# A change to a kernel

A Trainium2 kernel in raw Bass. Each change is traced through the code before it is run; then its result is given, and at the end why.

## The inputs

From the reference program:

~~~python
kernel_name = 'mk_prb_d1_jaxref_r4_b4ee80'
~~~

The reference program's inputs, by name, type and shape:

~~~text
L0_attn_x: float32 [2, 2048, 256]
L0_attn_Wq: float32 [256, 256]
L0_attn_Wk: float32 [256, 256]
L0_attn_Wv: float32 [256, 256]
L0_attn_Wo: float32 [256, 256]
L0_attn_bo: float32 [256]
L0_ffn_router_w: float32 [8, 256]
L0_ffn_expert_w1: float32 [8, 1024, 256]
L0_ffn_expert_w2: float32 [8, 256, 1024]
~~~

## The kernel

This version passes the check below. Parts that the changes do not touch are left out, as marked.

~~~python
from contextlib import ExitStack
import concourse.bass as bass
from concourse import mybir
ALU = mybir.AluOpType
ACT = mybir.ActivationFunctionType
F32 = mybir.dt.float32
F16 = mybir.dt.float16
I32 = mybir.dt.int32
AX = mybir.AxisListType.X
P = 128
B, SEQ, D = 2, 2048, 256
TOK = B * SEQ
NT = TOK // P
NW = SEQ // P
HEADS, LH, DH = 16, 4, 16
GD = (HEADS - LH) * DH
LD = LH * DH
KC = D // P
E, F, TOPK = 8, 1024, 2
FC = F // P
G = 2 * P
NG = (TOK * TOPK + E * (G - 1)) // G
NB = G // P * NG
PAD = P
BIG = 3.0e38
XS, WS, HS, AS = 256.0, 64.0, 16.0, 64.0
QS = 16.0
UN_XW, UN_AW, UN_HW = 1 / (XS * WS), 1 / (AS * WS), 1 / (HS * WS)
# ... lines 29 to 36 stand in the diff
        def sb(name, shape, dt=F32):
            return ctx.enter_context(nc.sbuf_tensor(name, shape, dt))
        def sem(name):
            return ctx.enter_context(nc.semaphore(name))
        def pair(name, shape, dt=F32):
            return [sb(f"{name}{b}", shape, dt) for b in range(2)]
        xn_rows = nc.dram_tensor("xn_rows", (TOK + PAD, D), F32).ap()
        w1h, w1l = sb("w1h", [P, E * KC * F], F16), sb("w1l", [P, E * KC * F], F16)
        w2h, w2l = sb("w2h", [P, E * FC * D], F16), sb("w2l", [P, E * FC * D], F16)
# ... lines 46 to 52 stand in the diff
        bias = sb("bias", [P, D])
        minus_half = sb("minus_half", [P, 1])
        scores = sb("scores", [P, NT, E])
        xin, xn, xb = pair("xin", [P, D]), pair("xn", [P, D]), pair("xb", [P, D])
        stats, mv = pair("stats", [P, 6]), pair("mv", [P, 2])
        veps, rstd = pair("veps", [P, 1]), pair("rstd", [P, 1])
        xth, xtl = pair("xth", [P, D], F16), pair("xtl", [P, D], F16)
        low_row = sb("low_row", [P, LH + 1])
        qm, qt, kt = pair("qm", [P, P], F16), pair("qt", [P, P], F16), pair("kt", [P, 2, 2 * P], F16)
        val = [pair(f"val{b}_", [P, VC]) for b in range(2)]
        qmax, qsum, qrec = pair("qmax", [P, 12]), pair("qsum", [P, 12]), pair("qrec", [P, 12])
# ... lines 64 to 77 stand in the diff
            for m in shape:
                n *= m
            flat = t[:].rearrange("p a b -> p (a b)") if len(t.shape) == 3 else (
                t[:].rearrange("p a b c -> p (a b c)") if len(t.shape) == 4 else t[:])
            if dt is F16:
                ap = flat[:, off:off + n // 2].bitcast(F16)
            else:
                ap = flat[:, off:off + n]
                if dt is not F32:
                    ap = ap.bitcast(dt)
            names = "abcd"[:len(shape)]
            if len(shape) == 1:
                return ap
            return ap.rearrange(f"p ({' '.join(names)}) -> p {' '.join(names)}",
                                **{c: m for c, m in zip(names[:-1], shape[:-1])})
        small = spare[1]
        c0 = 0
        sm = {}
        for name, shape, dt in (("m1", (NT,), F32), ("m2", (NT,), F32), ("pm", (NT,), F32), ("ed", (NT,), F32),
                                ("dn", (NT,), F32), ("val", (NT, TOPK, 2), F32), ("rk", (NT, TOPK), F32),
                                ("ri", (NT, TOPK), I32), ("rp", (NT, TOPK), I32),
                                ("pos", (NT * TOPK,), F32), ("blk", (NT * TOPK,), F32), ("order", (E,), F32),
                                ("one", (NT,), F32), ("pcol", (1,), F32), ("tok", (NT,), F32), ("jiota", (NG,), F32)):
            n = 1
            for m in shape:
                n *= m
            sm[name] = view(small, c0, *shape, dt=dt)
# ... lines 105 to 115 stand in the diff
        x_loaded = [sem(f"x_loaded{b}") for b in range(2)]
        xn_stored = [sem(f"xn_stored{b}") for b in range(2)]
# ... lines 118 to 131 stand in the diff
                    jobs.append((lambda n, k=k, m=m, c=c: wqk[n][:, k, m, :, c, :],
                                 wsrc[name][:, k, 0:LD].rearrange("p (h e) -> p h e", e=DH)))
        with nc.Block() as block:
            @block.sync
# ... lines 136 to 143 stand in the diff
                    sp.dma_start(stage[m][:], w[0:P, :]).then_inc(w_loaded[m], 16)
                sp.wait_ge(zeroed, 1)
                sp.dma_start(xn_rows[TOK:TOK + PAD, :], zero_rows).then_inc(padded, 16)
                sp.dma_start(out[TOK:TOK + PAD, :], zero_rows).then_inc(padded, 16)
                sp.wait_ge(got_c, 16)
                sp.wait_ge(padded, 32)
            @block.gpsimd
            def _(pool):
                pool.memset(ident[:], 0.0).then_inc(pool_const, 1)
                pool.memset(causal[:, 0:2 * P], 0.0).then_inc(pool_const, 1)
                pool.memset(causal[:, 2 * P:3 * P], BIG).then_inc(pool_const, 1)
# ... lines 155 to 167 stand in the diff
                        pool.affine_select(out=v, in_=v, compare_op=ALU.is_ge, fill=0.0, base=base,
                                           pattern=[[sign, width // DH], [0, DH]],
                                           channel_multiplier=mult).then_inc(pool_const, 1)
                        step += 1
                for base, mult, sign in ((-DH, 1, -32), (31, -1, 32)):
                    pool.wait_ge(pool_const, step)
                    pool.affine_select(out=low_row[:, 0:LH], in_=low_row[:, 0:LH], compare_op=ALU.is_ge, fill=0.0,
                                       base=base, pattern=[[sign, LH]], channel_multiplier=mult).then_inc(pool_const, 1)
                    step += 1
                pool.memset(sm["one"], 1.0)
                for name, pattern, base, mult in (("order", [-1, E], E, 0), ("jiota", [1, NG], 0, 0),
                                                  ("pcol", [0, 1], 0, 1), ("tok", [P, NT], -TOK, 1)):
                    ins = pool.iota(sm[name], pattern=[pattern], base=base, channel_multiplier=mult,
                                    allow_small_or_imprecise_dtypes=True)
                ins.then_inc(pool_const, 1)
                pool.wait_ge(s["veps_in"], 1)
# ... lines 184 to 201 stand in the diff
                dve.wait_ge(s["stats_in"], 1)
                dve.bn_aggr(mv[0][:], stats[0][:]).then_inc(s["aggregated"], 1)
                dve.wait_ge(s["aggregated"], 1)
                dve.tensor_scalar(veps[0][:], mv[0][:, 1:2], 1e-5, None, ALU.add).then_inc(s["veps_in"], 1)
                dve.wait_ge(s["rstd_in"], 1)
                dve.tensor_scalar(xn[0][:], xin[0][:], mv[0][:, 0:1], rstd[0][:], ALU.subtract,
                                  ALU.mult).then_inc(s["xn_in"], 1)
                for c, (dst, src) in enumerate(jobs):
# ... lines 210 to 217 stand in the diff
        def stepper(eng, name, first):
            value = eng.alloc_register(name)
            eng.reg_mov(value, first)
            def wait(semaphore, written_out=None):
                if written_out is not None:
                    eng.wait_ge(semaphore, written_out)
                else:
                    eng.wait_ge(semaphore, value)
                    eng.reg_add(value, value, 1)
            return wait
        class Step:
            def __init__(self, eng, i, b, u=None):
                self.eng, self.i, self.b, self.u = eng, i, b, i % 2 if u is None else u
            def has(self, off):
                return not isinstance(self.i, int) or 0 <= 2 * self.i + self.b + off < NT
            def last(self, n):
                return isinstance(self.i, int) and 2 * self.i + self.b == NT + n
            def row(self, off):
                return (self.b + off) % 2
            def window(self, off):
                return self.i + (self.b + off) // 2
            def odd(self, off):
                return (self.u + (self.b + off) // 2) % 2
            def own(self, off):
                return slice(self.odd(off) * P, (self.odd(off) + 1) * P)
            def first_row(self, off):
                return (self.row(off) * NW + self.window(off)) * P
            def wait(self, semaphore, off):
                c = self.b + off + 1
                if isinstance(self.i, int):
                    if 2 * self.i + c > 0:
                        self.eng.wait_ge(semaphore, 2 * self.i + c)
                else:
                    self.eng.wait_ge(semaphore, 2 * self.i + c)
# ... lines 252 to 267 left out
        def three(pe, dst, lhs, rhs, chunks):
            terms = [(k, a, c) for k in chunks for a, c in ((0, 0), (0, 1), (1, 0))]
            for n, (k, a, c) in enumerate(terms):
                ins = pe.matmul(dst, lhs(a, k), rhs(c, k), start=(n == 0), stop=(n == len(terms) - 1))
            return ins
        b_xnt, b_tok0, b_tok1, b_s, b_ctx, b_att, b_out = bank[0], bank[1], bank[2], bank[3:5], bank[5], bank[6], bank[7]
        TE = NT * E
        eq, oh1, oh2, rest = (view(ss, c * TE, NT, E) for c in range(4))
        rank, prod = view(spare[0], 0, NT, E), view(spare[0], TE, NT, E)
# ... lines 277 to 293 left out
        routed, rconst = sem("routed"), sem("rconst")
        gate_exp, counted, mapped = sem("gate_exp"), sem("counted"), sem("mapped")
        both_in, val_in, hot_in = sem("both_in"), sem("val_in"), sem("hot_in")
        vals_in, vals2_in, hot_used = sem("vals_in"), sem("vals2_in"), sem("hot_used")
        zeros_in = sem("zeros_in")
        def route_constants(pool):
            pool.wait_ge(s["att_ps"], NT)
# ... lines 301 to 307 left out
            pool.affine_select(out=tri, in_=tri, compare_op=ALU.is_gt, fill=0.0, base=0,
                               pattern=[[1, P]], channel_multiplier=-1).then_inc(rconst, 1)
        def route_values(pool):
            val = sm["val"].rearrange("p t c v -> p (t c) v")
            pool.wait_ge(val_in, 1)
            with pool.Fori(0, NT * TOPK // CH // MB) as i:
                for m in range(MB):
# ... lines 315 to 317 left out
                    pool.tensor_tensor(blk_vals[m][:, 0, :, :], onehot_blk[m][:, 0:1, :].to_broadcast([P, 2, NB]),
                                       val[:, col, :].rearrange("p c v -> p (c v)").unsqueeze(2)
                                       .to_broadcast([P, 2, NB]), ALU.mult).then_inc(vals_in, 1)
        def route_act(act):
            act.wait_ge(gate_exp, 1)
            act.activation(sm["ed"], sm["dn"], ACT.Exp).then_inc(gate_exp, 1)
            val = sm["val"].rearrange("p t c v -> p (t c) v")
            act.wait_ge(val_in, 1)
            with act.Fori(0, NT * TOPK // CH // MB) as i:
                for m in range(MB):
# ... lines 328 to 330 left out
                    for v in range(2):
                        ins = act.activation(blk_vals[m][:, 1, v, :], onehot_blk[m][:, 1, :], ACT.Copy,
                                             scale=val[:, col, v])
                    ins.then_inc(vals2_in, 1)
# ... lines 335 to 341 left out
        def route_tables(pe):
            pe.wait_ge(zeros_in, 1)
            pe.matmul(bank[2][:, 0:2 * NB], zeros[:, 0:P], zeros, start=True, stop=False, skip_group_check=True)
            with pe.Fori(0, NT * TOPK // CH // MB) as i:
                for m in range(MB):
                    pe.wait_ge(vals_in, MB * i + m + 1)
                    pe.wait_ge(vals2_in, MB * i + m + 1)
                    for c in range(CH):
                        ins = pe.matmul(bank[2][:, 0:2 * NB], onehot_pos[m][:, c, :],
# ... lines 351 to 364 left out
        def route_top2(dve):
# ... lines 366 to 376 left out
            dve.tensor_tensor(both, oh1, oh2, ALU.add).then_inc(both_in, 1)
            dve.tensor_tensor(sm["dn"], sm["m2"], sm["m1"], ALU.subtract).then_inc(gate_exp, 1)
        def route_slots(dve):
            dve.wait_ge(s["att_ps"], NT)
# ... lines 381 to 386 left out
            dve.tensor_copy(sm["val"][:, :, :, 0], sm["tok"].unsqueeze(2).to_broadcast([P, NT, TOPK])).then_inc(val_in, 1)
# ... lines 388 to 411 left out
        def route_onehots(dve):
            with dve.Fori(0, NT * TOPK // CH // MB) as i:
                for m in range(MB):
# ... lines 415 to 418 left out
                    dve.tensor_tensor(onehot_pos[m], pos_iota.unsqueeze(1).to_broadcast([P, CH, P]),
                                      sm["pos"][:, cols].unsqueeze(2).to_broadcast([P, CH, P]),
# ... lines 421 to 424 left out
            then(dve, dve.tensor_tensor(cmp, incb.unsqueeze(1).to_broadcast([P, NG, E]),
                                   sm["jiota"].unsqueeze(2).to_broadcast([P, NG, E]), ALU.is_le))
            then(dve, dve.tensor_reduce(ta[:, 0:NG], cmp, AX, ALU.add))
# ... lines 428 to 431 left out
            then(dve, dve.tensor_scalar(tb, table[:, 0, :], 0.0, sm["pcol"], ALU.is_equal, ALU.mult))
            then(dve, dve.scalar_tensor_tensor(out=slot_row, in0=table[:, 0, :], scalar=float(TOK), in1=tb,
                                          op0=ALU.add, op1=ALU.add))
        with nc.Block() as block:
            @block.sync
            def _(sp):
                def load_x(t, off):
                    sp.dma_start(xin[t.row(off)][:], x[DS(t.first_row(off), P), :]).then_inc(x_loaded[t.row(off)], 16)
                def load_weights(t, off):
                    m, w = t.row(off), (w1c, w2c)[t.row(off)]
                    sp.dma_start(stage[m][:], w[DS(t.window(off) * P, P), :]).then_inc(w_loaded[m], 16)
                def store_xn(t, off):
                    b = t.row(off)
                    t.wait(s["xn_in"], off)
                    sp.dma_start(xn_rows[DS(t.first_row(off), P), :], xn[b][:]).then_inc(xn_stored[b], 16)
                def step(t):
                    if t.has(-3):
                        b = t.row(-3)
                        t.wait(s["res_in"], -3)
                        sp.dma_start(out[DS(t.first_row(-3), P), :], res[b][:]).then_inc(res_stored[b], 16)
                    if t.has(-2):
                        b = t.row(-2)
                        t.wait(s["res_in"], -4)
                        sp.dma_start(xb[b][:], x[DS(t.first_row(-2), P), :]).then_inc(xb_loaded[b], 16)
# ... lines 456 to 462 left out
                first = Step(sp, 0, 0)
                store_xn(first, 0)
                load_x(first, 2)
                steps(sp, step)
                for b in range(2):
                    sp.wait_ge(xn_stored[b], 16 * NW)
                    sp.wait_ge(res_stored[b], 16 * NW)
            @block.gpsimd
            def _(pool):
                wait_hi = tile_stepper(pool, "hi_value", 0)
                def step(t):
                    if t.has(-1):
                        b = t.row(-1)
                        t.wait(s["kexp_in"], -1)
                        pool.tensor_tensor(ke[b][:, 0:GD], ke[b][:, 0:GD], krelu[b][:], ALU.add).then_inc(s["ke_in"], 1)
                    if t.has(1):
# ... lines 479 to 484 stand in the diff
                        if t.last(1):
                            route_constants(pool)
                        t.wait_dma(xb_loaded, -2)
                        pool.tensor_tensor(xb[b][:], xb[b][:], bias[:], ALU.add).then_inc(s["xb_in"], 1)
                    if t.has(0):
# ... lines 490 to 492 left out
                        pool.tensor_scalar(stage[m][:], stage[m][:], WS, 1.0, ALU.mult, ALU.mult).then_inc(s["stage_up"], 1)
                        t.wait(s["stage_up"], 0)
                        pool.tensor_tensor(lo[:, DS(t.window(0) * F, F)], stage[m][:], hi[:, DS(t.window(0) * F, F)],
                                           ALU.subtract).then_inc(s["stage_lo"], 1)
# ... lines 497 to 500 left out
                steps(pool, step)
                route_values(pool)
            @block.scalar
            def _(act):
                def step(t):
                    if t.has(0):
                        b = t.row(0)
                        t.wait(s["xnt"], 0)
                        t.wait(s["tok1"], -2)
                        act.activation(xth[b][:], b_xnt[:, 0:D], ACT.Copy, scale=XS).then_inc(s["xth_in"], 1)
                        hi = (w1h, w2h)[b]
# ... lines 512 to 522 stand in the diff
                            t.wait(s[f"negmax{half}"], -1)
                            t.wait(s["rrec_in"], -3)
                            for h in range(2 * half, 2 * half + 2):
                                ins = act.activation(ss[:, h, :], ss[:, h, :], ACT.Exp, scale=-1.0,
                                                     bias=negmax[b][:, h:h + 1], accum_out=rsum[b][:, h:h + 1])
# ... lines 528 to 536 stand in the diff
                        t.wait(s["qt_in"], -2)
                        act.activation(qm[b][:], b_xnt[:, D:D + P], ACT.Copy,
                                       scale=low_row[:, LH:LH + 1]).then_inc(s["qm_in"], 1)
                        t.wait(s["head3"], -2)
                        act.activation(kt[b][:, 0, t.own(0)], b_xnt[:, D + P:D + 2 * P], ACT.Copy,
                                       scale=QS * UN_XW).then_inc(s["kh_in"], 1)
                        t.wait(s["qsub_in"], 0)
                        act.activation(qs[b][:, 0:GD], qs[b][:, 0:GD], ACT.Exp, scale=UN_XW).then_inc(s["qexp_in"], 1)
                    if t.has(-1):
                        t.wait(s["pt_ps"], -1)
                        t.wait(s["att_ps"], -2)
                        act.activation(pt[:, 2:4, :, :], b_s[1][:].rearrange("p (h c n) -> p h c n", h=2, c=2),
                                       ACT.Copy).then_inc(s["ptb_in"], 1)
                    if t.has(0):
                        b = t.row(0)
                        t.wait(s["ctx_ps"], -2)
                        act.activation(ke[b][:, 0:GD], b_tok0[:, CK:CK + GD], ACT.Relu, scale=-UN_XW)\
                            .then_inc(s["kneg_in"], 1)
                        t.wait(s["ke_in"], -2)
                        act.activation(krelu[b][:], b_tok0[:, CK:CK + GD], ACT.Relu, scale=UN_XW)
                        act.activation(scores[:, DS(b * NW + t.window(0), 1), :], b_tok0[:, CR:CR + E], ACT.Copy,
                                       scale=UN_XW).then_inc(s["tok0_read"], 1)
                        t.wait(s["kneg_in"], 0)
                        act.activation(ke[b][:, 0:GD], ke[b][:, 0:GD], ACT.Exp, scale=-1.0).then_inc(s["kexp_in"], 1)
# ... lines 561 to 580 stand in the diff
                        t.wait(s["kt_in"], -1)
                        for k in range(KC):
                            ins = pe.transpose(b_xnt[:, k * P:(k + 1) * P], xn[b][:, k * P:(k + 1) * P], ident[:])
                        ins.then_inc(s["xnt"], 1)
                    if t.has(-1):
                        t.wait(s["kt_in"], -1)
# ... lines 587 to 615 stand in the diff
                        t.wait(s["qgt_in"], -2)
                        for g in range(2):
                            ins = pe.transpose(b_ctx[:, g * P:(g + 1) * P], qs[b][:, g * P:(g + 1) * P], ident[:])
                        ins.then_inc(s["qgt_ps"], 1)
                        t.wait(s["ke_in"], -1)
                        t.wait(s["v_in"], -1)
# ... lines 622 to 639 stand in the diff
                        t.wait(s["tok0_read"], -1)
                        xt = (xth[b], xtl[b])
                        lhs = lambda a, k: xt[a][:, k * P:(k + 1) * P]
                        three(pe, b_tok0[:, 0:CV], lhs, lambda c, k: wtok[c][:, k, 0:CV],
                              range(KC)).then_inc(s["tok0"], 1)
                        for m in range(2):
                            ins = three(pe, b_xnt[:, D + m * P:D + (m + 1) * P],
                                        lambda a, k: wqk[a][:, k, m, :, :, :].rearrange("p h c e -> p (h c e)"),
                                        lambda c, k: xt[c][:, k * P:(k + 1) * P], range(KC))
                        ins.then_inc(s["qk"], 1)
                    if t.has(-1):
                        for half in range(2):
                            t.wait(s[f"prob{half}"], -1)
                            for h in range(2 * half, 2 * half + 2):
                                for c in range(2):
                                    c0 = (h % 2) * 2 * P + c * P
                                    ins = pe.transpose(b_s[half][:, c0:c0 + P], ss[:, h, c * P:(c + 1) * P], ident[:])
                        ins.then_inc(s["pt_ps"], 1)
                    if t.has(0):
                        t.wait(s["v_in"], -1)
                        t.wait(s["new_in"], -1)
                        three(pe, b_tok1[:, 0:D], lhs, lambda c, k: wtok[c][:, k, CV:NTOKC],
                              range(KC)).then_inc(s["tok1"], 1)
                def step_or_route(t):
                    step(t)
# ... lines 665 to 669 left out
            def _(dve):
                def spread(ap, n):
                    return ap.unsqueeze(len(ap.shape)).to_broadcast([*ap.shape, n])
                def heads(ap):
                    return ap.rearrange("p (h e) -> p h e", e=DH)
# ... lines 675 to 680 left out
                def variance_of(t, off):
# ... lines 682 to 685 left out
                    dve.tensor_scalar(veps[b][:], mv[b][:, 1:2], 1e-5, None, ALU.add).then_inc(s["veps_in"], 1)
                def normed(t, off):
# ... lines 688 to 691 left out
                    dve.tensor_scalar(xn[b][:], xin[b][:], mv[b][:, 0:1], rstd[b][:], ALU.subtract,
                                      ALU.mult).then_inc(s["xn_in"], 1)
                def masked(t, half):
                    wait_scores[half](s[f"head{2 * half + 1}"], t)
                    mask = causal[:, 0:2 * P] if t.odd(-1) else causal[:, P:3 * P]
                    for h in (2 * half, 2 * half + 1):
                        c0 = (h % 2) * 2 * P
                        ins = dve.tensor_tensor_reduce(ss[:, h, :], b_s[half][:, c0:c0 + 2 * P], mask,
                                                       DH ** -0.5 / QS ** 2, BIG, ALU.add, ALU.min,
                                                       negmax[t.row(-1)][:, h:h + 1])
                    ins.then_inc(s[f"negmax{half}"], 1)
                def step(t):
                    if t.has(-3):
                        b = t.row(-3)
                        t.wait(s["pr_ps"], -3)
                        t.wait(s["xb_in"], -3)
                        t.wait_dma(res_stored, -5)
                        dve.scalar_tensor_tensor(out=res[b][:], in0=b_out[:, D:2 * D], scalar=UN_AW, in1=xb[b][:],
                                                 op0=ALU.mult, op1=ALU.add).then_inc(s["res_in"], 1)
                    if t.has(0):
                        b = t.row(0)
                        t.wait(s["xth_in"], 0)
                        dve.scalar_tensor_tensor(out=xtl[b][:], in0=b_xnt[:, 0:D], scalar=XS, in1=xth[b][:],
                                                 op0=ALU.mult, op1=ALU.subtract).then_inc(s["xtl_in"], 1)
                    if t.has(1):
                        mean_of(t, 1)
                    if t.has(1):
                        variance_of(t, 1)
                    if t.has(-1):
                        t.wait(s["pt_ps"], -2)
                        masked(t, 0)
# ... lines 723 to 735 stand in the diff
                        t.wait(s["ctx_ps"], -1)
# ... lines 737 to 754 stand in the diff
                    if t.has(-1):
                        b = t.row(-1)
                        t.wait(s["den_in"], -1)
                        dve.reciprocal(rden[b][:], den[b][:]).then_inc(s["rden_in"], 1)
                    if t.has(0):
                        b = t.row(0)
                        t.wait(s["tok0"], 0)
                        dve.tensor_reduce(qmax[b][:], heads(b_tok0[:, CQ:CQ + GD]), AX, ALU.max).then_inc(s["qmax_in"], 1)
                    if t.has(-1):
                        b = t.row(-1)
                        t.wait(s["rden_in"], -1)
                        dve.tensor_tensor(qgt[b][:].rearrange("p g (u n) -> p g u n", u=2),
                                          b_ctx[:, 0:D].rearrange("p (g u n) -> p g u n", g=2, u=2),
                                          spread(rden[b][:], P // 2), ALU.mult).then_inc(s["qgt_in"], 1)
                    if t.has(0):
# ... lines 770 to 772 left out
                        dve.tensor_tensor(heads(qs[b][:, 0:GD]), heads(b_tok0[:, CQ:CQ + GD]), spread(qmax[b][:], DH),
                                          ALU.subtract).then_inc(s["qsub_in"], 1)
# ... lines 775 to 778 left out
                    if t.has(0):
# ... lines 780 to 782 left out
                        dve.scalar_tensor_tensor(out=qt[b][:], in0=b_xnt[:, D:D + P], scalar=-QS * UN_XW, in1=qm[b][:],
                                                 op0=ALU.mult, op1=ALU.subtract).then_inc(s["qt_in"], 1)
                        dve.scalar_tensor_tensor(out=kt[b][:, 1, t.own(0)], in0=b_xnt[:, D + P:D + 2 * P],
                                                 scalar=QS * UN_XW, in1=kt[b][:, 0, t.own(0)],
                                                 op0=ALU.mult, op1=ALU.subtract).then_inc(s["kt_in"], 1)
                    if t.has(-1):
                        t.wait(s["pt_ps"], -1)
                        t.wait(s["att_ps"], -2)
                        dve.tensor_copy(pt[:, 0:2, :, :], b_s[0][:].rearrange("p (h c n) -> p h c n", h=2, c=2))\
                           .then_inc(s["pta_in"], 1)
                    if t.has(0):
                        b = t.row(0)
                        t.wait(s["qexp_in"], 0)
                        dve.tensor_reduce(qsum[b][:], heads(qs[b][:, 0:GD]), AX, ALU.add).then_inc(s["qsum_in"], 1)
                        t.wait(s["qsum_in"], 0)
                        dve.reciprocal(qrec[b][:], qsum[b][:]).then_inc(s["qrec_in"], 1)
                        t.wait(s["qrec_in"], 0)
                        dve.tensor_tensor(heads(qs[b][:, 0:GD]), heads(qs[b][:, 0:GD]), spread(qrec[b][:], DH),
                                          ALU.mult).then_inc(s["qn_in"], 1)
                def step_or_route(t):
                    step(t)
# ... lines 804 to 810 left out
        FQ = FC // 4
# ... lines 812 to 817 left out
        hh, hl = view(pt, 0, FC, G, dt=F16), view(spare[0], 0, FC, G, dt=F16)
        names = ("xgt xgh_in xgl_in h0 h1 h2 h3 hid0 hid1 hid2 hid3 hh0 hh1 hh2 hh3 hl0 hl1 hl2 hl3 "
                 "y_ps0 y_ps1 y_in0 y_in1 from_in to_in").split()
        e = {n: sem("e_" + n) for n in names}
        gathered = [sem(f"gathered{m}") for m in range(2)]
        scattered = [sem(f"scattered{m}") for m in range(2)]
# ... lines 824 to 839 left out
        with nc.Block() as block:
            @block.gpsimd
            def _(pool):
# ... lines 843 to 854 left out
                def step(i, m):
# ... lines 856 to 873 left out
            def _(pe):
                for n in ("xgt", "h0", "h1", "h2", "h3", "y_ps0", "y_ps1"):
                    pe.sem_inc(e[n], 2)
                def turn_rows(i, m, ahead):
# ... lines 878 to 882 left out
                    for h in range(H):
                        for c in range(KC):
                            c0 = c * G + h * P
                            ins = pe.transpose(bX[:, c0:c0 + P], xg[n][h][:, c * P:(c + 1) * P], ident[:])
                    ins.then_inc(e["xgt"], 1)
                def first(i, m, ahead, between=lambda: None):
# ... lines 889 to 894 left out
                    for f in range(FC):
# ... lines 896 to 899 left out
                        ins = three(pe, bH[f // FQ][:, f % FQ * G:(f % FQ + 1) * G],
# ... lines 901 to 904 left out
                def step(i, m):
# ... lines 906 to 908 left out
                    for h in range(H):
                        pe.wait_ge(e[f"y_in{h}"], upto(i, m, -1))
                        for f in range(FC):
                            if h == 0 and f % FQ == 0:
                                pe.wait_ge(e[f"hl{f // FQ}"], upto(i, m))
                            for a, c in ((0, 0), (0, 1), (1, 0)):
                                ins = pe.matmul(bY[h][:, 0:D], (hh, hl)[a][:, f, h * P:(h + 1) * P],
# ... lines 916 to 922 left out
            def _(act):
                for n in ("xgh_in", "hid0", "hid1", "hid2", "hid3", "hh0", "hh1", "hh2", "hh3"):
                    act.sem_inc(e[n], 2)
                def rows_hi(i, m, ahead):
# ... lines 927 to 931 left out
                    act.activation(xh[n].rearrange("p k n -> p (k n)"), bX[:], ACT.Copy,
                                   scale=XS).then_inc(e["xgh_in"], 1)
# ... lines 934 to 942 left out
                def step(i, m):
# ... lines 944 to 953 left out
            def _(dve):
# ... lines 955 to 971 left out
                def step(i, m):
# ... lines 973 to 1015 left out
~~~

## The check

Each version is built for the chip and then run in the instruction-level simulator with its race detector on. The run must end, and the outputs must be finite and agree with the reference within bounds. A version can fail by a data race, a semaphore race, a deadlock, NaN or inf, wrong values, a read of memory that it has not written, or a refusal by the build. The simulator fills memory that was never written with NaN and refuses most reads of bytes that still belong to an earlier tile. The race detector takes semaphore waits and drains, with what follows from them, as order. Queue order serves between TensorE's matmuls and transposes, except in the row-tile case below; on another engine it does not order a compute instruction's write after an earlier compute instruction's read, whatever the distance. It also counts as data races, when nothing orders them, two engines on one PSUM bank and 32-partition quadrant, reads included; two matmuls from different row tiles of one tiling mode into one bank and quadrant; and two Pool instructions in which different Q7 cores both read or both write the same 16 partitions, the cores being counted from each operand's start partition. A wait on an engine's compute instruction covers its earlier compute instructions. Most reads of SBUF or PSUM bytes last written under another tensor's name are refused, padding included.

## Change 1, to the kernel above

~~~diff
--- before.py
+++ after.py
@@ -29,8 +29,10 @@
 CQ, CK, CR, CV = 0, GD, 2 * GD, 2 * GD + E
 NTOKC = CV + D
 GA, GB = 128, 64
-CTX = GA + 1 + GB + 1
-VC = LD + CTX
+CTX = 1 + GA + GB + 1
+CB = 1 + GA
+VL = 2 * LD
+VC = VL + CTX
 DS = bass.ds
 def block_kernel(nc, x, wq, wk, wv, wo, bo, rwt, w1c, w2c, out):
     with ExitStack() as ctx:
@@ -46,7 +48,8 @@
         stage = pair("stage", [P, F])
         wtok = [sb(f"wtok{n}", [P, KC, NTOKC], F16) for n in "hl"]
         wqk = [sb(f"wqk{n}", [P, KC, 2, LH, 2, DH], F16) for n in "hl"]
-        wout = [sb(f"wout{n}", [P, KC, D], F16) for n in "hl"]
+        wout = [sb(f"wout{n}", [P, 3, D], F16) for n in "hl"]
+        wide_row, low_bit = sb("wide_row", [P, 1]), sb("low_bit", [P, 1])
         ident = sb("ident", [P, P])
         causal = sb("causal", [P, 3 * P])
         ctx_mask = sb("ctx_mask", [P, CTX])
@@ -64,14 +67,14 @@
         qs, krelu, ke = pair("qs", [P, D]), pair("krelu", [P, GD]), pair("ke", [P, D])
         ss, pt = sb("ss", [P, LH, 2 * P]), sb("pt", [P, LH, 2, P])
         spare = pair("spare", [P, LH, 2 * P])
-        negmax, rsum, rrec = pair("negmax", [P, LH]), pair("rsum", [P, LH]), pair("rrec", [P, LH])
+        negmax, rsum, rrec = pair("negmax", [P, LH]), pair("rsum", [P, LH]), pair("rrec", [P, 2 * LD])
         cum, cum0 = pair("cum", [P, CTX]), pair("cum0", [P, CTX])
         new0, new1 = pair("new0", [P, CTX]), pair("new1", [P, CTX])
         den, rden = pair("den", [P, 2, 2]), pair("rden", [P, 2, 2])
         qgt = pair("qgt", [P, 2, P])
         attn, res = pair("attn", [P, D]), pair("res", [P, D])
         rows_from, rows_to = pair("rows_from", [P, 2], I32), pair("rows_to", [P, 2], I32)
-        ath, atl = pair("ath", [P, D], F16), pair("atl", [P, D], F16)
+        ath, atl = pair("ath", [P, 3 * P], F16), pair("atl", [P, 3 * P], F16)
         bank = [ctx.enter_context(nc.psum_tensor(f"bank{n}", [P, 512], F32)) for n in range(8)]
         def view(t, off, *shape, dt=F32):
             n = 1
@@ -105,11 +108,11 @@
             c0 += n if dt is not F16 else (n + 1) // 2
         got_w, got_c = sem("got_w"), sem("got_c")
         pool_const, zeroed, padded = sem("pool_const"), sem("zeroed"), sem("padded")
-        w_hi, w_lo = sem("w_hi"), sem("w_lo")
+        w_hi, w_lo, low_in = sem("w_hi"), sem("w_lo"), sem("low_in")
         names = ("stats_in aggregated veps_in rstd_in xn_in xb_in xnt xth_in xtl_in tok0 qk tok1 qm_in kh_in qt_in kt_in "
                  "v_in kneg_in kexp_in qmax_in qsub_in qexp_in tok0_read qsum_in qrec_in qn_in ke_in qgt_ps "
                  "head0 head1 head2 head3 negmax0 negmax1 prob0 prob1 pt_ps pta_in ptb_in ctx_ps new0_in new_in "
-                 "cum0_in den_in rden_in qgt_in att_ps rrec_in lin_in attn_in cum_in at_ps ath_in atl_in pr_ps res_in "
+                 "cum0_in den_in rden_in qgt_in att_ps rrec_in latt_in cum_in ath_in atl_in loch_in locl_in pr_ps res_in "
                  "stage_up stage_hi stage_lo").split()
         opened = sem("opened")
         s = {n: sem(n) for n in names}
@@ -118,14 +121,15 @@
         res_stored = [sem(f"res_stored{b}") for b in range(2)]
         xb_loaded = [sem(f"xb_loaded{b}") for b in range(2)]
         w_loaded = [sem(f"w_loaded{b}") for b in range(2)]
-        wsrc = {"q": ss[:, 0:2, :], "k": ss[:, 2:4, :], "v": spare[0][:, 0:2, :], "o": spare[0][:, 2:4, :]}
+        wsrc = {"q": ss[:, 0:2, :], "k": ss[:, 2:4, :], "v": spare[0][:, 0:2, :]}
+        osrc = view(pt, 0, 3, D)
         rsrc = qs[0][:, 0:KC * E].rearrange("p (k e) -> p k e", k=KC)
         zero_rows = kt[0][:].rearrange("p a n -> p (a n)").bitcast(F32)
         jobs = [(lambda n: wtok[n][:, :, CQ:CQ + GD], wsrc["q"][:, :, LD:D]),
                 (lambda n: wtok[n][:, :, CK:CK + GD], wsrc["k"][:, :, LD:D]),
                 (lambda n: wtok[n][:, :, CR:CR + E], rsrc),
                 (lambda n: wtok[n][:, :, CV:CV + D], wsrc["v"]),
-                (lambda n: wout[n][:], wsrc["o"])]
+                (lambda n: wout[n][:], osrc)]
         for k in range(KC):
             for m, name in enumerate("qk"):
                 for c in range(2):
@@ -136,8 +140,14 @@
             def _(sp):
                 for b in range(2):
                     sp.dma_start(xin[b][:], x[b * SEQ:b * SEQ + P, :]).then_inc(x_loaded[b], 16)
-                for name, w in (("q", wq), ("k", wk), ("v", wv), ("o", wo)):
+                for name, w in (("q", wq), ("k", wk), ("v", wv)):
                     sp.dma_start(wsrc[name], w.rearrange("(k p) n -> p k n", p=P)).then_inc(got_w, 16)
+                sp.dma_start(osrc[:, 0, :], wo[LD:LD + GA, :]).then_inc(got_w, 16)
+                for c in range(2):
+                    sp.dma_start(osrc[c * GB:(c + 1) * GB, 1, :], wo[LD + GA:D, :]).then_inc(got_w, 16)
+                    for h in range(LH):
+                        p0 = 2 * DH * h + DH * c
+                        sp.dma_start(osrc[p0:p0 + DH, 2, :], wo[h * DH:(h + 1) * DH, :]).then_inc(got_w, 16)
                 sp.dma_start(rsrc, rwt.rearrange("(k p) n -> p k n", p=P)).then_inc(got_w, 16)
                 sp.dma_start(bias[:], bo.partition_broadcast(P)).then_inc(got_c, 16)
                 for m, w in enumerate((w1c, w2c)):
@@ -155,13 +165,16 @@
                 pool.memset(ctx_mask[:], 1.0).then_inc(pool_const, 1)
                 pool.memset(minus_half[:], -0.5).then_inc(pool_const, 1)
                 pool.memset(low_row[:], -QS * UN_XW).then_inc(pool_const, 1)
-                pool.wait_ge(pool_const, 6)
+                pool.memset(wide_row[:], AS).then_inc(pool_const, 1)
+                pool.wait_ge(pool_const, 7)
+                pool.affine_select(out=wide_row[:], in_=wide_row[:], compare_op=ALU.is_ge, fill=0.0, base=-GB,
+                                   pattern=[[0, 1]], channel_multiplier=1).then_inc(pool_const, 1)
                 pool.affine_select(out=ident[:], in_=ident[:], compare_op=ALU.not_equal, fill=1.0, base=0,
                                    pattern=[[-1, P]], channel_multiplier=1).then_inc(pool_const, 1)
                 pool.affine_select(out=causal[:, P:2 * P], in_=causal[:, P:2 * P], compare_op=ALU.is_ge,
                                    fill=BIG, base=0, pattern=[[-1, P]], channel_multiplier=1).then_inc(pool_const, 1)
-                step = 8
-                for c0, width in ((0, GA), (GA + 1, GB)):
+                step = 10
+                for c0, width in ((1, GA), (CB, GB)):
                     v = ctx_mask[:, c0:c0 + width].rearrange("p (h e) -> p h e", e=DH)
                     for base, mult, sign in ((0, 1, -DH), (DH - 1, -1, DH)):
                         pool.wait_ge(pool_const, step)
@@ -184,18 +197,18 @@
                 pool.tensor_tensor(rstd[0][:], veps[0][:], minus_half[:], ALU.pow).then_inc(s["rstd_in"], 1)
             @block.scalar
             def _(act):
-                act.wait_ge(got_w, 80)
+                act.wait_ge(got_w, 16 * 15)
                 for dst, src in jobs:
                     act.activation(dst(0), src, ACT.Copy, scale=WS).then_inc(w_hi, 1)
             @block.vector
             def _(dve):
                 for b in range(2):
                     dve.memset(kt[b][:], 0.0).then_inc(zeroed, 1)
-                    dve.memset(val[b][1][:, 0:LD], 0.0)
+                    dve.memset(val[b][1][:, 0:VL], 0.0)
                     dve.memset(cum[b][:], 0.0)
                     dve.memset(ke[b][:, GD:D], 0.0)
                     for odd in range(2):
-                        dve.memset(val[b][odd][:, LD + GA:LD + GA + 1], 1.0)
+                        dve.memset(val[b][odd][:, VL:VL + 1], 1.0)
                         dve.memset(val[b][odd][:, VC - 1:VC], 1.0)
                 dve.wait_ge(x_loaded[0], 16)
                 dve.bn_stats(stats[0][:], xin[0][:]).then_inc(s["stats_in"], 1)
@@ -210,8 +223,10 @@
                     dve.wait_ge(w_hi, c + 1)
                     dve.scalar_tensor_tensor(out=dst(1), in0=src, scalar=WS, in1=dst(0),
                                              op0=ALU.mult, op1=ALU.subtract).then_inc(w_lo, 1)
-                dve.wait_ge(pool_const, 14)
-                dve.tensor_reduce(low_row[:, LH:LH + 1], low_row[:, 0:LH], AX, ALU.add)
+                dve.wait_ge(pool_const, 16)
+                dve.tensor_reduce(low_row[:, LH:LH + 1], low_row[:, 0:LH], AX, ALU.add).then_inc(low_in, 1)
+                dve.wait_ge(low_in, 1)
+                dve.tensor_scalar(low_bit[:], low_row[:, LH:LH + 1], -1 / (QS * UN_XW), None, ALU.mult)
                 dve.wait_ge(w_lo, len(jobs))
                 for b in range(2):
                     dve.memset(qs[b][:, GD:D], 0.0)
@@ -479,6 +494,10 @@
                         rstd_of(t, 1)
                     if t.has(-2):
                         b = t.row(-2)
+                        t.wait(s["loch_in"], -2)
+                        t.wait(s["pr_ps"], -4)
+                        pool.tensor_tensor(atl[b][:, 2 * P:3 * P], attn[b][:, 0:P], ath[b][:, 2 * P:3 * P],
+                                           ALU.subtract).then_inc(s["locl_in"], 1)
                         t.wait(s["new_in"], -2)
                         t.wait(s["att_ps"], -2)
                         pool.tensor_tensor(cum[b][:], cum0[b][:], new1[b][:], ALU.add).then_inc(s["cum_in"], 1)
@@ -512,11 +531,6 @@
                         t.wait_dma(w_loaded, 0)
                         act.activation(hi[:, DS(t.window(0) * F, F)], stage[b][:], ACT.Copy, scale=WS)\
                             .then_inc(s["stage_hi"], 1)
-                    if t.has(-2):
-                        b = t.row(-2)
-                        t.wait(s["att_ps"], -2)
-                        t.wait(s["at_ps"], -4)
-                        act.activation(attn[b][:, LD:D], b_att[:, LD:D], ACT.Copy).then_inc(s["lin_in"], 1)
                     for half in range(2):
                         if t.has(-1):
                             b = t.row(-1)
@@ -528,9 +542,18 @@
                             ins.then_inc(s[f"prob{half}"], 1)
                         if half == 0 and t.has(-2):
                             b = t.row(-2)
-                            t.wait(s["at_ps"], -2)
+                            t.wait(s["att_ps"], -2)
                             t.wait(s["pr_ps"], -4)
-                            act.activation(ath[b][:], b_out[:, 0:D], ACT.Copy, scale=AS).then_inc(s["ath_in"], 1)
+                            t.wait(s["locl_in"], -4)
+                            act.activation(ath[b][:, 0:P], b_att[:, 0:P], ACT.Copy, scale=AS)
+                            act.activation(attn[b][:, P:D], b_att[:, 3 * P:4 * P], ACT.Copy, scale=AS)
+                            act.activation(ath[b][:, P:2 * P], b_att[:, P:2 * P], ACT.Copy,
+                                           scale=wide_row[:]).then_inc(s["ath_in"], 1)
+                    if t.has(-2):
+                        b = t.row(-2)
+                        t.wait(s["latt_in"], -2)
+                        act.activation(ath[b][:, 2 * P:3 * P], attn[b][:, 0:P], ACT.Copy,
+                                       scale=low_bit[:]).then_inc(s["loch_in"], 1)
                     if t.has(0):
                         b = t.row(0)
                         t.wait(s["qk"], 0)
@@ -561,20 +584,36 @@
                         t.wait(s["att_ps"], -2)
                         t.wait(s["tok1"], 0)
                         v = val[b][t.odd(0)]
-                        act.activation(v[:, 0:LD + GA], b_tok1[:, 0:LD + GA], ACT.Copy, scale=UN_XW)
-                        act.activation(v[:, LD + GA + 1:VC - 1], b_tok1[:, LD + GA:D], ACT.Copy,
+                        act.activation(v[:, 0:VL].rearrange("p (h c e) -> p h c e", h=LH, c=2),
+                                       b_tok1[:, 0:LD].rearrange("p (h e) -> p h e", e=DH).unsqueeze(2)
+                                       .to_broadcast([P, LH, 2, DH]), ACT.Copy, scale=UN_XW)
+                        act.activation(v[:, VL + 1:VC - 1], b_tok1[:, LD:D], ACT.Copy,
                                        scale=UN_XW).then_inc(s["v_in"], 1)
                 steps(act, step)
                 route_act(act)
             @block.tensor
             def _(pe):
+                def scores_of(t, h):
+                    if t.has(-1):
+                        b, c0, r = t.row(-1), (h % 2) * 2 * P, slice(32 * h, 32 * h + 32)
+                        if h % 2:
+                            t.wait(s[f"head{h - 1}"], -1)
+                        for a in range(2):
+                            ins = pe.matmul(b_s[h // 2][:, c0:c0 + 2 * P], qt[b][r, :], kt[b][r, a, :],
+                                            start=(a == 0), stop=(a == 1))
+                        ins.then_inc(s[f"head{h}"], 1)
                 def step(t):
                     if t.has(-3):
                         b = t.row(-3)
                         t.wait(s["atl_in"], -3)
+                        t.wait(s["locl_in"], -3)
+                        t.wait(s["res_in"], -4)
                         at = (ath[b], atl[b])
-                        three(pe, b_out[:, D:2 * D], lambda a, k: at[a][:, k * P:(k + 1) * P],
-                              lambda c, k: wout[c][:, k, :], range(KC)).then_inc(s["pr_ps"], 1)
+                        terms = [(0, 0, 0), (0, 0, 1), (0, 1, 0), (1, 1, 0), (1, 1, 1), (2, 1, 0), (2, 1, 1)]
+                        for n, (k, a, c) in enumerate(terms):
+                            ins = pe.matmul(b_out[:, D:2 * D], at[a][:, k * P:(k + 1) * P], wout[c][:, k, :],
+                                            start=(n == 0), stop=(n == len(terms) - 1))
+                        ins.then_inc(s["pr_ps"], 1)
                     if t.has(0):
                         b = t.row(0)
                         t.wait(s["xn_in"], 0)
@@ -587,29 +626,28 @@
                     if t.has(-2):
                         t.wait(s["ptb_in"], -2)
                         t.wait(s["pta_in"], -2)
-                    for h in range(LH):
-                        if h % 2 and t.has(-1):
-                            t.wait(s[f"head{h - 1}"], -1)
-                        for a in range(2):
-                            if t.has(-1):
-                                b, c0, r = t.row(-1), (h % 2) * 2 * P, slice(32 * h, 32 * h + 32)
-                                ins = pe.matmul(b_s[h // 2][:, c0:c0 + 2 * P], qt[b][r, :], kt[b][r, a, :],
-                                                start=(a == 0), stop=(a == 1))
-                                if a == 1:
-                                    ins.then_inc(s[f"head{h}"], 1)
-                            if t.has(-2):
-                                b, c = t.row(-2), slice(h * DH, (h + 1) * DH)
-                                pe.matmul(b_att[:, c], pt[:, h, a, :], val[b][a][:, c],
-                                          start=(a == 0), stop=(a == 1))
+                    scores_of(t, 0)
+                    scores_of(t, 2)
                     if t.has(-2):
                         b = t.row(-2)
+                        t.wait(s["rrec_in"], -2)
+                        t.wait(s["atl_in"], -3)
+                        for a in range(2):
+                            for h in range(LH):
+                                r = slice(32 * h, 32 * h + 32)
+                                pe.matmul(b_att[r, 2 * P:3 * P], val[b][a][:, r], pt[:, h, a, :],
+                                          start=(a == 0), stop=(a == 1))
+                        pe.transpose(b_att[:, 3 * P:4 * P], rrec[b][:], ident[:])
                         t.wait(s["qgt_in"], -2)
                         for u, state in enumerate((cum[b], cum0[b])):
                             r = slice(64 * u, 64 * u + 64)
-                            pe.matmul(b_att[r, LD:LD + GA], qgt[b][:, 0, r], state[:, 0:GA], start=True, stop=True)
-                            ins = pe.matmul(b_att[r, LD + GA:D], qgt[b][:, 1, r], state[:, GA + 1:GA + 1 + GB],
-                                            start=True, stop=True)
+                            pe.matmul(b_att[:, r], state[:, 1:CB], qgt[b][:, 0, r], start=True, stop=True)
+                            for c in range(2):
+                                ins = pe.matmul(b_att[c * GB:(c + 1) * GB, P + 64 * u:P + 64 * u + 64],
+                                                state[:, CB:CB + GB], qgt[b][:, 1, r], start=True, stop=True)
                         ins.then_inc(s["att_ps"], 1)
+                    scores_of(t, 1)
+                    scores_of(t, 3)
                     if t.has(-1):
                         b = t.row(-1)
                         t.wait(s["qn_in"], -1)
@@ -622,18 +660,11 @@
                         v = val[b][t.odd(-1)]
                         for u, dst in ((0, b_ctx[:, D:D + CTX]), (1, b_tok1[:, D:D + CTX])):
                             r = slice(64 * u, 64 * u + 64)
-                            pe.matmul(dst[:, 0:GA + 1], ke[b][r, 0:GA], v[r, LD:LD + GA + 1],
+                            pe.matmul(dst[:, 0:CB], ke[b][r, 0:GA], v[r, VL:VL + CB],
                                       start=True, stop=True)
-                            ins = pe.matmul(dst[:, GA + 1:CTX], ke[b][r, GA:2 * GA], v[r, LD + GA + 1:VC],
+                            ins = pe.matmul(dst[:, CB:CTX], ke[b][r, GA:2 * GA], v[r, VL + CB:VC],
                                             start=True, stop=True)
                         ins.then_inc(s["ctx_ps"], 1)
-                    if t.has(-2):
-                        b = t.row(-2)
-                        t.wait(s["attn_in"], -2)
-                        t.wait(s["res_in"], -3)
-                        for k in range(KC):
-                            ins = pe.transpose(b_out[:, k * P:(k + 1) * P], attn[b][:, k * P:(k + 1) * P], ident[:])
-                        ins.then_inc(s["at_ps"], 1)
                     if t.has(0):
                         b = t.row(0)
                         t.wait(s["xtl_in"], 0)
@@ -723,13 +754,15 @@
                     if t.has(-2):
                         b = t.row(-2)
                         t.wait(s["prob1"], -2)
-                        dve.reciprocal(rrec[b][:], rsum[b][:]).then_inc(s["rrec_in"], 1)
+                        dve.reciprocal(rrec[b][:].rearrange("p (h e) -> p h e", e=32), spread(rsum[b][:], 32)).then_inc(s["rrec_in"], 1)
                     if t.has(-2):
                         b = t.row(-2)
-                        t.wait(s["rrec_in"], -2)
-                        t.wait(s["lin_in"], -2)
-                        dve.tensor_tensor(heads(attn[b][:, 0:LD]), heads(b_att[:, 0:LD]), spread(rrec[b][:], DH),
-                                          ALU.mult).then_inc(s["attn_in"], 1)
+                        t.wait(s["ath_in"], -2)
+                        dve.tensor_tensor(attn[b][:, 0:P], b_att[:, 2 * P:3 * P], attn[b][:, P:D],
+                                          ALU.mult).then_inc(s["latt_in"], 1)
+                        dve.scalar_tensor_tensor(out=atl[b][:, 0:2 * P], in0=b_att[:, 0:2 * P], scalar=AS,
+                                                 in1=ath[b][:, 0:2 * P], op0=ALU.mult,
+                                                 op1=ALU.subtract).then_inc(s["atl_in"], 1)
                     if t.has(-1):
                         b = t.row(-1)
                         masked(t, 1)
@@ -737,18 +770,13 @@
                         t.wait(s["cum_in"], -3)
                         dve.tensor_tensor(new0[b][:], b_ctx[:, D:D + CTX], ctx_mask[:], ALU.mult).then_inc(s["new0_in"], 1)
                         dve.tensor_tensor(new1[b][:], b_tok1[:, D:D + CTX], ctx_mask[:], ALU.mult).then_inc(s["new_in"], 1)
-                        dve.tensor_scalar(den[b][:, :, 0], cum[b][:, GA:CTX:GB + 1], 1e-6, None, ALU.add)
+                        dve.tensor_scalar(den[b][:, :, 0], cum[b][:, 0:CTX:CTX - 1], 1e-6, None, ALU.add)
                         t.wait(s["new0_in"], -1)
                         dve.tensor_tensor(cum0[b][:], cum[b][:], new0[b][:], ALU.add).then_inc(s["cum0_in"], 1)
-                    if t.has(-2):
-                        b = t.row(-2)
-                        t.wait(s["ath_in"], -2)
-                        dve.scalar_tensor_tensor(out=atl[b][:], in0=b_out[:, 0:D], scalar=AS, in1=ath[b][:],
-                                                 op0=ALU.mult, op1=ALU.subtract).then_inc(s["atl_in"], 1)
                     if t.has(-1):
                         b = t.row(-1)
                         t.wait(s["cum0_in"], -1)
-                        dve.tensor_scalar(den[b][:, :, 1], cum0[b][:, GA:CTX:GB + 1], 1e-6, None,
+                        dve.tensor_scalar(den[b][:, :, 1], cum0[b][:, 0:CTX:CTX - 1], 1e-6, None,
                                           ALU.add).then_inc(s["den_in"], 1)
                     if t.has(1):
                         normed(t, 1)
~~~

### Trace

1. Hunks in order.
- Layout: `CTX = 1 + GA + GB + 1` = 194, `CB` = 129, `VL` = 128, `VC` = 322.
- `wout` gets 3 blocks; `wide_row` and `low_bit` are new.
- `rrec` becomes [P,128]; `ath`/`atl` become [P,384].
- Semaphores: `low_in`, `latt_in`, `loch_in`, `locl_in` come in; `lin_in`, `attn_in`, `at_ps` go.
- Setup: `osrc` is a view of `pt`, with more `got_w` loads and new `pool_const` counts.
- Setup DVE: `val` ones and zeros move, and `low_bit` is computed.
- Pool: the `atl` block 2 subtraction.
- ACT: `lin_in` copy removed; `ath` is read from `b_att`; block 2 uses `low_bit`; `val` is written doubled.
- PE: `scores_of`, a seven-term projection, transposed attention in bank 6 with a `rrec` transpose, and the `b_out` transposes removed.
- DVE: wide reciprocal, `latt_in`, `atl` moved, `den` slices.

2. Layout. The mask blocks sit at columns 1..128 and 129..192, and the ones at 0 and 193. `0:CTX:CTX-1` gives columns 0 and 193, two elements, which match the ones at `VL` and `VC - 1`. The context matmuls write 129 and 65 columns, 194 in all, ending at column 450 of 512. `v[:, VL+1:VC-1]` is 192 wide, like `b_tok1[:, LD:D]`. These agree.

3. Setup loads. q, k, v make 3, `osrc` block 0 makes 1, the c loop makes 2·(1+4) = 10, and `rsrc` makes 1. The total is 15, as in `act.wait_ge(got_w, 16 * 15)`. `osrc` needs 768 of the 1024 columns of `pt`. Partitions of block 2 are 32h+16c..+15, which cover all 128. Block 1 gets 64 rows at 0 and 64. Every byte that the `wout` job reads is written, under the name `pt`.

4. `pool_const`. Seven memsets, then three selects, reach 10; `step = 10`. Four mask selects give 14 and two for `low_row` give 16. DVE waits for 16 before the reduce. `low_in` then separates the reduce from the read for `low_bit`, as a same-engine read after write needs.

5. Does the split arithmetic hold? `low_row` survives on partitions 32h+16..32h+31, so `low_bit` is 1 there and 0 elsewhere. In block 2, `ath` holds the rounded value on c=1 rows and 0 on c=0 rows. The `atl` difference then holds the whole value on c=0 rows and the residual on c=1 rows. Both rows meet the same `wo` row, so (2,1,0) and (2,1,1) sum high and low parts. Block 1 does the same through `wide_row`, which is 0 below partition 64. Block 0 has its three usual terms. The values are as intended.

6. Is the accumulation in bank 6 sound? The local matmuls write quadrant h with `start=(a == 0)`. With a outermost, the four groups are open together, but in four different quadrants. The Trainium skill's PSUM page says that groups in different quadrants of one bank are independent. All use K=128, so no row tiles differ among them. The transpose and the state matmuls start after these groups have closed, and they clear bits, not data.

7. Do the score matmuls collide? Heads 0 and 2 go to banks 3 and 4. Heads 1 and 3 wait for `head0` and `head2` of the same tile through `t.wait(s[f"head{h - 1}"], -1)`. The row-tile conflict is closed.

8. Next come the PE's new waits. Write T = 2i+b. `Step.wait(sem, off)` waits for T+off+1 when that is positive. PE step T now runs: `scores_of(t, 0)`, `scores_of(t, 2)`, then under `t.has(-2)` `t.wait(s["rrec_in"], -2)`, `t.wait(s["atl_in"], -3)`, the attention block, and only then `scores_of(t, 1)` and `scores_of(t, 3)`. Who increments `rrec_in` for tile T-2, and in which step?

9. DVE step T increments it under `t.has(-2)`: `dve.reciprocal(rrec[b][:]...).then_inc(s["rrec_in"], 1)`. Immediately before it on the same queue stands `if t.has(-1): t.wait(s["pt_ps"], -2); masked(t, 0)`. `masked` begins with `wait_scores[half](s[f"head{2 * half + 1}"], t)`, which for half 0 is a wait on `head1`. It then reads `b_s[0]`, both heads, into `ss`, with `negmax[t.row(-1)]`: the scores of tile T-1.

10. The definition of `wait_scores` is left out. Its value is bounded by the data: `masked` in step T reads head 1 of tile T-1, which is the T-th increment of `head1`. A lower value would leave that read unordered in the passing version. So the wait is for T.

11. Trips by hand.
- T=0: neither block runs.
- T=1: `has(-1)` holds and `has(-2)` does not. PE issues heads 0, 2, 1, 3 with no `rrec_in` wait, and `head1` = 1. DVE runs `masked(1, 0)` and issues no reciprocal. `rrec_in` = 0.
- T=2: PE issues heads 0 and 2, then waits for `rrec_in` ≥ 1. DVE reaches `masked(2, 0)` and waits for `head1` ≥ 2. The second `head1` increment lies in `scores_of(t, 1)`, behind the PE's wait. The first `rrec_in` increment lies behind DVE's wait.

12. Can something else release either side? The `rrec_in` increment appears only on that reciprocal; ACT only waits on it, `t.wait(s["rrec_in"], -3)`, which at T=3 wants 1. That fits a count with no priming. `head1` is incremented only in `scores_of`. Could the queues pass the blocked instruction? PE may pull weight loads ahead, but matmuls keep program order, and VectorE is strict FIFO. The cycle stays closed.

13. Did the old order have it? The removed PE loop issued all four heads between the attention matmuls with no `rrec_in` wait. `rrec` was consumed by DVE itself through `t.wait(s["rrec_in"], -2)`. The dependency of PE on `rrec` is new with the transpose `pe.transpose(b_att[:, 3 * P:4 * P], rrec[b][:], ident[:])`.

14. Remaining places, briefly. The ACT reads of `b_att` follow `att_ps`, and the DVE reads follow `ath_in`, so the two readers of bank 6 do not overlap. PE's rewrite of bank 6 waits for `atl_in` at -3, which comes after both DVE reads. The `pr_ps` matmuls wait for `atl_in`, `locl_in` and `res_in`. The ACT broadcast input has three free dimensions, [4,2,16]. The M=32 outputs start at 0/32/64/96, legal column tiles.

15. Weighing. The layout, counts, split and bank use hold. One fault is certain on every schedule: in step T=2 PE waits for `rrec_in` while DVE, ahead of that increment, waits for `head1`, which PE issues later. It comes before any output is stored. The forecast is a deadlock between TensorE and VectorE at the third tile step.

Verdict before the run: it deadlocks (chance of passing: 3 in 100).

### Result

The version deadlocked.

~~~text
DeadlockException: Deadlock detected!
simulate(): machine quiescent with 67 timeline(s) still parked — deadlock:
  core 0 I-1548: parked on SemWait { wait: SyncWait { sync_type: semaphore, id: 156, ant_name: Some("rrec_in"), wait_mode: sem_ge_imm, wait_value: Some(1), wait_reg: None }, receive_overhead_ns: 29 }
  core 0 I-221: parked on SemWait { wait: SyncWait { sync_type: semaphore, id: 113, ant_name: Some("xn_in"), wait_mode: sem_ge_imm, wait_value: Some(4), wait_reg: None }, receive_overhead_ns: 0 }
  core 0 I-2714: parked on SemWait { wait: SyncWait { sync_type: semaphore, id: 138, ant_name: Some("head1"), wait_mode: sem_ge_imm, wait_value: Some(2), wait_reg: None }, receive_overhead_ns: 7 }
[cut]
~~~

## Trying a fix

Steps 9 to 12 of the trace already found this fault. PE's `t.wait(s["rrec_in"], -2)` at T=2 is the message's `rrec_in` wait for 1; `masked(t, 0)` ahead of the reciprocal is its `head1` wait for 2. The `xn_in` wait for 4 follows from the stalled DVE; the rest is cut.

~~~diff
--- before.py
+++ after.py
@@ -754,8 +754,4 @@
                     if t.has(-2):
                         b = t.row(-2)
-                        t.wait(s["prob1"], -2)
-                        dve.reciprocal(rrec[b][:].rearrange("p (h e) -> p h e", e=32), spread(rsum[b][:], 32)).then_inc(s["rrec_in"], 1)
-                    if t.has(-2):
-                        b = t.row(-2)
                         t.wait(s["ath_in"], -2)
                         dve.tensor_tensor(attn[b][:, 0:P], b_att[:, 2 * P:3 * P], attn[b][:, P:D],
@@ -819,4 +815,8 @@
                         dve.tensor_copy(pt[:, 0:2, :, :], b_s[0][:].rearrange("p (h c n) -> p h c n", h=2, c=2))\
                            .then_inc(s["pta_in"], 1)
+                        b = t.row(-1)
+                        t.wait(s["prob1"], -1)
+                        dve.reciprocal(rrec[b][:].rearrange("p (h e) -> p h e", e=32),
+                                       spread(rsum[b][:], 32)).then_inc(s["rrec_in"], 1)
                     if t.has(0):
                         b = t.row(0)
~~~

Step T now issues the reciprocal for tile T-1 after `pt_ps` and `att_ps`, so PE step T+1 finds `rrec_in` ready before its odd heads. The `att_ps` wait also covers the earlier transpose of the same `rrec` buffer, and the counts stay the same. The first run never reached the attention block, so its four open groups in bank 6, the transposed values and the left-out routing remain untested. These risks are real but smaller than the case for a pass. Chance of passing: 70 in 100.

The patched version passed the check.

The pass confirms the cause and bears out the forecast: the four open groups, the transposed values and the routing met no fault. It does not prove the other hunks one by one, and the patched version was not run on a chip. The patch cures the cycle and gives up no part of the change. Its `t.wait(s["prob1"], -1)` is redundant, since the `pt_ps` wait in the same block already follows `prob1`.

## Why change 1 failed

The rule comes from the code, with the Trainium skill's TensorE page behind it: VectorE is strict FIFO, and TensorE pulls only weight loads ahead. Before the change TensorE did not wait for `rrec_in`, so in step T it could issue all four heads before the reciprocal for tile T-2 was done. A chip would hang too, since neither increment can come in any timing; not run there.

The trace in hindsight. The trace's forecast was right, and steps 9 and 11 decided it. Step 15 is false in "It comes before any output is stored": the setup block already stores zeros with `sp.dma_start(out[TOK:TOK + PAD, :], zero_rows)`; what is never reached is the first `res` store, under `t.has(-3)`. Step 10 inferred the value of `wait_scores`, whose definition is left out; the message confirms it. The pass of the patched version supports steps 2 to 7 and 14 in the simulator only, since the repair moves nothing but the reciprocal and its wait.

To carry over. When a change makes one engine wait for another's result, list what the producer waits for earlier on its own queue, follow those waits through other engines too, and check that none of it depends on an instruction that the waiting engine issues after the new wait. In a pipelined loop, begin at the first step where both blocks are active.
